# A change to a kernel

A Trainium2 kernel in raw Bass. Each change is traced through the code before it is run; then its result is given, and at the end why.

## The inputs

From the reference program:

~~~python
kernel_name = 'mk_conv_attn_hybrid_d4_conv_nhwc96_r4_de6c17'
~~~

The reference program's inputs, by name, type and shape:

~~~text
x: float32 [32, 56, 56, 24]
L0_conv_ln1_g: float32 [24]
L0_conv_ln1_b: float32 [24]
L0_conv_wq: float32 [24, 24]
L0_conv_wk: float32 [24, 24]
L0_conv_wv: float32 [24, 24]
L0_conv_wo: float32 [24, 24]
L0_conv_bo: float32 [24]
L0_conv_w1: float32 [24, 96]
L0_conv_b1: float32 [96]
L0_conv_w2: float32 [96, 24]
L0_conv_b2: float32 [24]
L0_conv_ln2_g: float32 [24]
L0_conv_ln2_b: float32 [24]
L1_conv_ln_w: float32 [24]
L1_conv_ln_b: float32 [24]
L1_conv_w_in: float32 [24, 96]
L1_conv_b_in: float32 [96]
L1_conv_conv_w: float32 [3, 3, 48, 24]
L1_conv_conv_b: float32 [24]
L2_attn_w1: float32 [48, 24]
L2_attn_bn1_gamma: float32 [48]
L2_attn_bn1_beta: float32 [48]
L2_attn_bn1_mean: float32 [48]
L2_attn_bn1_var: float32 [48]
L2_attn_r: float32 [48, 48]
L2_attn_i: float32 [48, 48]
L2_attn_rb: float32 [48]
L2_attn_ib: float32 [48]
L2_attn_w2: float32 [24, 48]
L2_attn_bn2_gamma: float32 [24]
L2_attn_bn2_beta: float32 [24]
L2_attn_bn2_mean: float32 [24]
L2_attn_bn2_var: float32 [24]
L2_ffn_W1: float32 [96, 24]
L2_ffn_b1: float32 [96]
L2_ffn_W2: float32 [24, 96]
L2_ffn_b2: float32 [24]
L3_attn_w1: float32 [48, 24]
L3_attn_bn1_gamma: float32 [48]
L3_attn_bn1_beta: float32 [48]
L3_attn_bn1_mean: float32 [48]
L3_attn_bn1_var: float32 [48]
L3_attn_r: float32 [48, 48]
L3_attn_i: float32 [48, 48]
L3_attn_rb: float32 [48]
L3_attn_ib: float32 [48]
L3_attn_w2: float32 [24, 48]
L3_attn_bn2_gamma: float32 [24]
L3_attn_bn2_beta: float32 [24]
L3_attn_bn2_mean: float32 [24]
L3_attn_bn2_var: float32 [24]
L3_ffn_W1: float32 [96, 24]
L3_ffn_b1: float32 [96]
L3_ffn_W2: float32 [24, 96]
L3_ffn_b2: float32 [24]
~~~

## The kernel

This version passes the check below. Parts that the changes do not touch are left out, as marked.

~~~python
import numpy as np
from contextlib import ExitStack
import concourse.bass as bass
from concourse import mybir
from concourse.alu_op_type import AluOpType as ALU
F32 = mybir.dt.float32
F16 = mybir.dt.float16
F8 = mybir.dt.float8e5
ACT = mybir.ActivationFunctionType
AX = mybir.AxisListType
B, HW, C = 32, 56, 24
NTOK = HW * HW
QI = 4
NQ = B // QI
RW = 32
WS, SHIFT, NH, DH = 7, 3, 3, 8
L = WS * WS
NW = HW // WS
TW = NW * L
HID = 96
HC = HID // RW
CI = 48
TR = 8
TT = TR * HW
NT = HW // TR
EPS = 1e-5
BIG = 1e30
LARGE = 3.4028234e38
AHEAD = 6
BLOCK = 64
PAIR = 2 * CI
YR = 64 + CI
VW = DH + 1
PADL = 64
STEPS = NW * NW // 2
SIDE = PADL + L
HEADS_OF = [(0, 1), (2, 0), (1, 2)]
PADW = HW + 2
KEEP = [("center", 128), ("variance", 128), ("hmask", 3), ("wo", 128),
        ("bo", 1), ("b2", 1), ("cb", 1), ("f3", 2 * HW)]
NBN = 2 * (QI * CI + 2 * RW + 1)
RAW = [("d1", 128), ("d2", 128), ("wq", 128), ("wk", 128), ("wv", 3 * QI * 2 * VW), ("w1", HC * 128),
# ... lines 43 to 48 left out
def offsets(table):
    at, out = 0, {}
    for name, n in table:
        out[name] = (at, n)
        at += n
    return out, at
KEEP_AT, KEEP_N = offsets(KEEP)
RAW_AT, RAW_N = offsets(RAW)
RAW_LOADED = RAW_AT["w2"][0]
LN_WIN1, LN_WIN2, LN_CONV, LN_FIRST = 0, 1, 2, 7
def LN_MIX(l):
    return 3 + 2 * l
def LN_FFN(l):
    return 4 + 2 * l
GROUPS, GROUP_AT = 2, [0, HW // 2]
CHUNKS = 4
CR = [HW // 2 // CHUNKS] * 2
CW = [n * HW for n in CR]
def chunk_rows(g, c):
    at = GROUP_AT[g] + CR[g] * c
    return slice(HW * at, HW * (at + CR[g]))
FFN_SLOTS = NT + 3
NP = 4
PR = HW // NP
PT = PR * HW
PH = PT // 2
def _tile_order():
    order = [(LN_WIN2, i) for i in range(NW)]
    order += [(LN_CONV, i) for i in range(NP)] + [(LN_MIX(0), i) for i in range(NP)]
    for l in range(2):
        for s in range(FFN_SLOTS):
            if s < NT:
                order.append((LN_FFN(l), s))
            if l == 0 and 0 <= s - 2 < NT:
                order.append((LN_MIX(1), s - 2))
            if l == 1 and s < NW:
                order.append((LN_WIN1, s))
    return order
LN_ORDER = _tile_order()
LN_N = len(LN_ORDER)
LN_AT = {t: k for k, t in enumerate(LN_ORDER)}
LN_AT.update({(LN_FIRST, i): i - NW for i in range(NW)})
def ln_count(q, k):
    return q * LN_N + NW + k + 1
def ln_width(which):
    return TW if which in (LN_FIRST, LN_WIN1, LN_WIN2) else TT
def in_pairs(which):
    return which in (LN_CONV, LN_MIX(0))
def two_before(k):
    return k >= 2 or -NW + 2 <= k < 0
def center_bank(k):
    which, i = LN_ORDER[k] if k >= 0 else (LN_FIRST, k + NW)
    if which == LN_FIRST:
        return 4 + i % 4
    if which == LN_WIN2:
        return 6
    assert not in_pairs(which)
    return {LN_MIX(1): 1, LN_WIN1: 1}.get(which, 0)
def variance_bank(k):
    which, i = LN_ORDER[k] if k >= 0 else (LN_FIRST, k + NW)
    if which == LN_FIRST:
        return 2 + i % 2
    assert not in_pairs(which)
    if which == LN_WIN2:
        return 7
    return {LN_MIX(1): 3, LN_WIN1: 3}.get(which, 2)
def user_before(bank, k):
    same = [j for j in range(0 if k >= 0 else -NW, k)
            if not (j >= 0 and in_pairs(LN_ORDER[j][0])) and bank(j) == bank(k)]
    return same[-1] if same else None
MLP_ORDER = [0, NW - 1] + list(range(1, NW - 1))
def rows_needed(i):
    rows = {(h - SHIFT) % HW // WS for h in range(PR * i, PR * i + PR)}
    return max(MLP_ORDER.index(w) for w in rows) + 1
def score_bank(k):
    return 2 if k < AHEAD and k % 2 else 0
def query_bank(u):
    return 6 if u else 5
def key_bank(u):
    return 7 if u else 4
def down_bank(i):
    return 6 + (i + 1) % 2
ST_H, ST_F1, ST_F2, ST_I1, ST_I2, ST_FFN = range(6)
FOLDS = 14
HALF = HW // 2 + 1
ST_STEPS = [HW // 4, CI // 4, FOLDS + 2, 2 * CI // 8, HW // 4, NT]
MIX_STEPS = sum(ST_STEPS[:ST_FFN])
LAYER_STEPS = sum(ST_STEPS)
def step_of(l, stage, j=0):
    return l * LAYER_STEPS + sum(ST_STEPS[:stage]) + j
def stage_of(n):
    n %= LAYER_STEPS
    for stage, steps in enumerate(ST_STEPS):
        if n < steps:
            return stage, n
        n -= steps
def bank_of(n):
    stage, j = stage_of(n)
    if stage in (ST_F1, ST_F2):
        return 2 * (j % 4)
    return j % 8
def step_before(n):
    stage, j = stage_of(n)
    deep = 4 if stage in (ST_F1, ST_F2) else 8
    return n - deep if j >= deep else None
def on_scalar(n):
    stage, j = stage_of(n)
    if stage == ST_F2:
        return j >= FOLDS
    return stage != ST_FFN and j % 2 == 0
def scalar_fills(n):
    return sum(on_scalar(i) for i in range(n))
def vector_fills(n):
    return n - scalar_fills(n)
FILLS = 2 * LAYER_STEPS
SC_FILLS, VE_FILLS = scalar_fills(FILLS), vector_fills(FILLS)
CHUNK = 6
def build_kernel(nc, x, keep, raw, g2, g4, out, nq=NQ):
    ctx = ExitStack()
    with ctx:
        def sb(name, shape, dt=F32):
            return ctx.enter_context(nc.sbuf_tensor(name, shape, dt))
        def sem(name):
            return ctx.enter_context(nc.semaphore(name))
# ... lines 173 to 177 left out
        f1_all = nc.dram_tensor("f1_all", (2, 121, CI * 2 * HW), F32, kind="Internal").ap()
# ... lines 179 to 207 left out
        ps = ctx.enter_context(nc.psum_tensor("ps", [128, 8, 512], F32))
        def K(name):
            at, n = KEEP_AT[name]
            return keep_sb[:, at:at + n]
        def R(name):
            at, n = RAW_AT[name]
            return area_h[:, at:at + n]
        xhc = xh[:, :].rearrange("p (w h) -> p w h", h=64)
        def part(area, at, *shape):
            n = int(np.prod(shape))
            v = area[:, at:at + n]
            if len(shape) == 2:
                v = v.rearrange("p (a b) -> p a b", b=shape[1])
            if len(shape) == 3:
                v = v.rearrange("p (a b c) -> p a b c", b=shape[1], c=shape[2])
            return v, at + n
# ... lines 224 to 239 left out
        def value_blocks(b, jj):
            base = ring[64 * jj:64 * jj + L, b, :, 32 * jj:32 * jj + 1]
            return bass.AP(base.tensor, base.offset,
                           [*base.ap[0:1], [NH * PADL, 2 * NW], [PADL + DH, NH], [1, DH]])
# ... lines 244 to 253 left out
        def zcols(a, c, m):
            at = 2 * HALF * (CI * a + c)
            return area_h[0:112, at:at + m]
# ... lines 257 to 300 left out
        half_folded = sem("back_half_clipped")
        extra, filled, sc_kept, ve_kept = (
            sem("input_pads_set"), sem("mixer_filled"), sem("mixer_kept_by_scalar"),
            sem("mixer_kept_by_vector"))
# ... lines 305 to 308 left out
        N_WIN, N_SETUP_VE = 33, 34
        block = ctx.enter_context(nc.Block())
        def pair_banks(i):
            return ps[:, 2 * i:2 * i + 2, 0:PH]
        def halves(v):
            return v.rearrange("p (c n) -> p c n", n=PH)
        @block.sync
        def _(sp):
# ... lines 317 to 319 left out
            def load(q):
                sp.dma_start(xw[:, :], x[bass.ds(q, 1), :, :].rearrange("a p n -> (a p) n")
                             ).then_inc(x_loaded, 16)
            def store(q):
                for a, b in ((0, NT - 1), (NT - 1, NT)):
                    sp.wait_ge(ffn_added, q * 2 * NT + NT + b)
                    for j in range(QI):
                        sp.dma_start(out[bass.ds(q, 1), C * j:C * j + C, TT * a:TT * b].rearrange("a p n -> (a p) n"),
                                     xs[RW * j:RW * j + C, TT * a:TT * b]).then_inc(stored, 16)
# ... lines 329 to 355 left out
            def load_transforms():
                for r in (0, 64):
                    sp.dma_start(g2_sb[r:r + HW, :, HW:3 * HW], g2[0:HW, 0:HALF, :]).then_inc(tables_loaded, 16)
                    sp.dma_start(g2_sb[r:r + HW, :, 0:HW], g2[64:64 + HW, 0:HALF, 0:HW]).then_inc(tables_loaded, 16)
                sp.wait_ge(gaps_zeroed, 1)
                for r in (0, 64):
                    for g in range(2):
                        sp.dma_start(g4_sb[r + HALF * g:r + HALF * (g + 1), :, g, :], g4[r:r + HALF, :, :]
                                     ).then_inc(tables_loaded, 16)
            def load_table(q, l):
                sp.dma_start(f1s[0:121, :, :], f1_all[l].rearrange("p (s n) -> p s n", n=2 * HW)
                             ).then_inc(table_loaded, 16)
            def write_max_rows(q):
                for t in range(NW):
                    sp.wait_ge(max_kept, q * NW + t + 1)
                    sp.wait_ge(q_masked, q * NW + t + 1)
                    for j in range(QI):
                        g, jj = j // 2, j % 2
                        sp.dma_start(
                            qm[RW * j + 28:RW * j + 29, t % 3, :, :].rearrange("p w (h n) -> p (w h) n", n=L),
                            mxt[NW * NH * g:NW * NH * g + NW * NH, t % 2, PADL * jj:PADL * jj + L]
                        ).then_inc(max_rows, 16)
            def tables(q, between):
                if q == 0:
                    sp.wait_ge(max_rows, NW * 64)
                    load_transforms()
                sp.wait_ge(attended, q * NW + NW)
                sp.wait_ge(table_stored, 2 * CI // CHUNK * 16)
                load_table(q, 0)
                sp.wait_ge(reordered, q * NW + NW)
                between()
                sp.wait_ge(filled, q * FILLS + step_of(0, ST_F2))
                load_table(q, 1)
            for q in range(nq - 1):
# ... lines 390 to 397 left out
        def _(gp):
            def zero_ring():
                gp.memset(area_z, 0.0).then_inc(pads_ready, 1)
            def zero_key_pads():
                gp.memset(qk[:, :, :, L:PADL], 0.0).then_inc(ring_ready, 1)
            def ones_in_ring():
                gp.sem_inc(passed_gp, 1)
                for jj in range(2):
                    r = slice(64 * jj, 64 * jj + L)
                    for h, c in ((0, 24), (1, 25), (2, 26), (0, 27)):
                        o = PADL * h + RW * jj + c
                        ins = gp.memset(ring[r, :, :, o:o + 1], 1.0)
                ins.then_inc(ring_ready, 1)
# ... lines 411 to 452 left out
            def input_pads():
                gp.memset(xhc[:, 1:HW, HW:64], 0.0)
                gp.memset(xhc[:, 0, HW + 1:64], 0.0)
                gp.tensor_copy(xhc[:, 0, HW:HW + 1], spike[:, :]).then_inc(extra, 1)
            def hidden_fp8(q, l):
                for i in range(NT):
                    k = l * NT + i
                    gp.wait_ge(f_relu, (q * 2 * NT + k + 1) * HC)
                    if k >= 2:
                        gp.wait_ge(f_down, q * 2 * NT + k - 1)
                    gp.sem_inc(passed_gp, 1)
                    gp.tensor_copy(hq8[:, i % 2, :, :], r16, saturate=False).then_inc(f_hid, 1)
            for q in range(nq):
# ... lines 466 to 474 left out
                for n_row, i in enumerate(MLP_ORDER):
                    gp.wait_ge(mlp_added, q * NW + n_row + 1)
                    gp.sem_inc(passed_gp, 1)
                    top = WS - SHIFT
                    rows = ((0, WS, WS * i + SHIFT),) if i < NW - 1 else (
                        (0, top, HW - top), (top, WS, 0))
                    cols = ((0, NW - 1, 0, WS, SHIFT), (NW - 1, NW, 0, top, HW - top),
# ... lines 482 to 489 left out
                input_pads()
                gp.wait_ge(filled, q * FILLS + step_of(0, ST_I1))
                gp.sem_inc(passed_gp, 1)
                input_pads()
                hidden_fp8(q, 0)
                gp.wait_ge(filled, q * FILLS + step_of(1, ST_I2))
                gp.sem_inc(passed_gp, 1)
                zero_ring()
# ... lines 498 to 505 left out
        def mixer_move(stage, j, n):
            bank = bank_of(n)
            if stage == ST_H:
                at = h1[0:121, 0:1, 4 * j:4 * j + 1]
                dst = bass.AP(at.tensor, at.offset, [*at.ap[0:1], [64, 2], [120, CI], [1, 4]])
                return dst, ps[0:121, bank, 0:4 * PAIR].rearrange("p (w a s) -> p a s w", a=2, s=CI)
            if stage == ST_F1:
                return (tt[0:120, :, :, 8 * j:8 * j + 8].rearrange("p r k (s g) -> p (r k) s g", g=2),
                        ps[0:120, bank:bank + 2, 0:TT].rearrange("p g (s n) -> p n s g", n=2 * HW))
            if stage == ST_F2:
                return (zz[j % 2][0:112, :, 0:HALF:HALF - 1].rearrange("p s k -> p k s"),
                        ps[0:112, bank, 0:2 * PAIR].rearrange("p (k s) -> p k s", k=2))
            if stage == ST_I1:
                c = 8 * (j // 2)
                return (vv[0:122, :, CI * (j % 2) + c:CI * (j % 2) + c + 8],
# ... lines 521 to 523 left out
        def folded(j, n):
            w = min(4, HALF - 2 - 4 * (j // 2))
            dst = zz[j % 2][0:112, :, 1 + 4 * (j // 2):1 + 4 * (j // 2) + w]
            src = ps[0:112, bank_of(n):bank_of(n) + 2, :].rearrange("p b (i s) -> p s (b i)", i=2)
            return dst, src[:, PAIR:2 * PAIR, 0:w], src[:, 0:PAIR, 0:w]
        @block.scalar
        def _(act):
            act.wait_ge(su_ve, 1)
            act.activation(R("var"), R("var"), ACT.Sqrt).then_inc(su_sc, 1)
            def square(q, which, i):
                k = LN_AT[which, i]
                w = ln_width(which)
                act.wait_ge(centered, ln_count(q, k))
                if two_before(k):
                    act.wait_ge(var_made, ln_count(q, k - 2))
                if in_pairs(which):
                    act.activation(halves(sq[:, k % 2, :]), pair_banks(i), ACT.Square).then_inc(squared, 1)
                    return
                act.activation(sq[:, k % 2, 0:w], ps[:, center_bank(k), 0:w], ACT.Square
                               ).then_inc(squared, 1)
            def invert(q, which, i):
# ... lines 545 to 547 left out
                if in_pairs(which):
                    w = PT
                    act.activation(halves(lv[:, k % 2, :]), pair_banks(i), ACT.Ln).then_inc(logged, 1)
                else:
                    act.activation(lv[:, k % 2, 0:w], ps[:, variance_bank(k), 0:w], ACT.Ln
                                   ).then_inc(logged, 1)
# ... lines 554 to 558 left out
            def norm(q, which):
                for i in range(NW + 1):
                    if i < NW:
                        square(q, which, i)
                    if i >= 1:
                        invert(q, which, i - 1)
# ... lines 565 to 613 left out
            def mlp(q):
                for u in range(2 * NW):
                    act.wait_ge(up_made, q * 2 * NW + u + 1)
                    if u >= 4:
                        act.wait_ge(down_made, q * NW + u // 2 - 1)
                    b = 2 * (u % 3)
                    act.activation(hid[0:HID, u % 4, :, :], ps[0:HID, b:b + 2, 0:TW], ACT.Gelu
                                   ).then_inc(geglu, 1)
# ... lines 622 to 648 left out
            def mixer(q, l):
                for st in range(ST_FFN):
                    for j in range(ST_STEPS[st]):
                        n = step_of(l, st, j)
                        if on_scalar(n):
                            act.wait_ge(filled, q * FILLS + n + 1)
                            dst, src = mixer_move(st, j, n)
                            act.activation(dst, src, ACT.Relu if st in (ST_H, ST_F2) else ACT.Copy
                                           ).then_inc(sc_kept, 1)
            def ffn(q, l):
                for s in range(FFN_SLOTS):
# ... lines 660 to 696 left out
        def _(ve):
            n_su, n_half = [0], [0]
            def su(ins):
                n_su[0] += 1
                ins.then_inc(su_ve, 1)
                ve.wait_ge(su_ve, n_su[0])
# ... lines 703 to 751 left out
            def scale(q, which, i, o, **kw):
                k = LN_AT[which, i]
                w = ln_width(which)
                ve.wait_ge(root, ln_count(q, k))
                a, b = ps[:, center_bank(k), 0:w], rs[:, k % 2, 0:w]
                if len(o.shape) == 3:
                    a, b = (v.rearrange("p (h w) -> p h w", w=o.shape[2]) for v in (a, b))
                if kw:
                    ve.sem_inc(passed_ve, 1)
                ve.tensor_tensor(o, a, b, ALU.mult, **kw).then_inc(normed, 1)
            def scale_pair(q, which, i, o):
                k = LN_AT[which, i]
                ve.wait_ge(root, ln_count(q, k))
                a, b = (v.rearrange("p (h w) -> p h w", w=HW)
                        for v in (xs[:, PT * i:PT * i + PT], rs[:, k % 2, :]))
                ve.tensor_tensor(o, a, b, ALU.mult).then_inc(normed, 1)
            def scale_conv(q, i):
                scale_pair(q, LN_CONV, i, pad[:, 1 + PR * i:1 + PR * (i + 1), 1:1 + HW])
            def scale_first(q, i):
                scale_pair(q, LN_MIX(0), i,
                           xhc[:, :, PR * i:PR * (i + 1)].rearrange("p w h -> p h w"))
            def scale_windows(q, which, i):
                scale(q, which, i, xh[:, TW * i:TW * i + TW])
            def scale_mix(q, l, i):
                scale(q, LN_MIX(l), i,
                      xhc[:, :, TR * i:TR * i + TR].rearrange("p w h -> p h w"))
# ... lines 778 to 837 left out
            def mlp(q):
                for i in range(NW):
                    ve.wait_ge(down_made, q * NW + i + 1)
                    row = MLP_ORDER[i]
                    sl = slice(TW * row, TW * row + TW)
                    ve.scalar_tensor_tensor(xw[:, sl], ps[:, down_bank(i), 0:TW], K("b2"), xw[:, sl],
                                            ALU.add, ALU.add).then_inc(mlp_added, 1)
# ... lines 845 to 861 left out
            def mixer(q, l):
                for st in range(ST_FFN):
                    for j in range(ST_STEPS[st]):
                        n = step_of(l, st, j)
                        if not on_scalar(n):
                            ve.wait_ge(filled, q * FILLS + n + 1)
                            if st == ST_F2:
                                dst, back, front = folded(j, n)
                                ve.tensor_scalar(dst, back, clip[:, 0:1], clip[:, 1:2], ALU.max, ALU.min
# ... lines 871 to 873 left out
                                ve.scalar_tensor_tensor(dst, front, 0.0, dst, ALU.max, ALU.add
                                                        ).then_inc(ve_kept, 1)
                                continue
                            dst, src = mixer_move(st, j, n)
                            if st == ST_H:
                                ins = ve.tensor_scalar(dst, src, 0.0, None, ALU.max)
                            else:
                                ins = ve.tensor_copy(dst, src)
                            ins.then_inc(ve_kept, 1)
            def ffn(q, l):
                o = l * (HC + 1)
                for s in range(FFN_SLOTS):
                    if s < NT:
                        n = step_of(l, ST_FFN, s)
                        ve.wait_ge(filled, q * FILLS + n + 1)
                        sl = slice(TT * s, TT * s + TT)
                        ve.scalar_tensor_tensor(xs[:, sl], ps[:, 7, 0:TT], bn_bias[:, l:l + 1],
                                                xs[:, sl], ALU.add, ALU.add).then_inc(ve_kept, 1)
                    if 0 <= s - 1 < NT:
                        scale(q, LN_FFN(l), s - 1, xq8[:, TT * (s - 1):TT * s], saturate=False)
# ... lines 894 to 930 left out
        def _(pe):
            def mm(o, a, b, start=True, stop=True):
                return pe.matmul(o, a, b, start=start, stop=stop)
            def blocks(bank, w, still, moving):
                for o in range(0, 128, BLOCK):
                    r = slice(o, o + BLOCK)
                    ins = mm(ps[r, bank, 0:w], still[r, r], moving[r, :])
                return ins
# ... lines 939 to 942 left out
            mm(ps[:, 1, 0:HC * 128], R("d2"), R("w1")).then_inc(su_pe, 1)
            mm(ps[0:CI, 1, HC * 128:HC * 128 + RW], R("win")[0:RW, :], R("d3")[0:RW, :]).then_inc(su_pe, 1)
            def conv_weights():
                pe.wait_ge(su_ve, N_WIN)
                mm(ps[:, 0, 0:9 * RW], R("d1")[0:CI, :], R("conv")[0:CI, :]).then_inc(su_pe, 1)
            def keep_busy(bank, n):
                for _ in range(n):
                    mm(ps[:, bank, 0:TT], K("center"), keep_sb[:, 0:TT])
            def center(q, which, i, src):
                k = LN_AT[which, i]
                w = ln_width(which)
                before = user_before(center_bank, k)
                if before is not None:
                    pe.wait_ge(normed, ln_count(q, before))
                blocks(center_bank(k), w, K("center"), src[:, w * i:w * i + w]).then_inc(centered, 1)
            def variance(q, which, i):
                k = LN_AT[which, i]
                w = ln_width(which)
                before = user_before(variance_bank, k)
                pe.wait_ge(squared, ln_count(q, k))
                if before is not None:
                    pe.wait_ge(logged, ln_count(q, before))
                blocks(variance_bank(k), w, K("variance"), sq[:, k % 2, 0:w]).then_inc(var_made, 1)
            def norm(q, which):
                for i in range(-2, NW):
                    if i == 1:
                        conv_weights()
                    if i + 2 < NW:
                        center(q, which, i + 2, xw)
                    if i >= 0:
                        variance(q, which, i)
                pe.wait_ge(su_ve, N_SETUP_VE)
                mm(ps[:, 0, 0:9 * RW], K("center"), wconv.rearrange("p t n -> p (t n)")).then_inc(su_pe, 1)
                mm(ps[:, 1, 0:2 * QI * CI], K("center"), mix1.rearrange("p l n -> p (l n)")).then_inc(su_pe, 1)
                pe.wait_ge(pads_ready, 3)
            def first_keys(q):
                xt = xh[:, 0:TW]
                blocks(key_bank(0), TW, wk, xt).then_inc(k_made, 1)
                blocks(query_bank(0), TW, wq, xt).then_inc(q_made, 1)
            def window_attention(q):
                def quadrants(bank, still, moving, w, dst):
                    for j in range(QI):
                        g, jj = j // 2, j % 2
                        r = slice(RW * j, RW * j + RW)
                        ins = mm(ps[PADL * jj:PADL * jj + PADL, bank + g, dst:dst + NH * L],
                                 still[r, w, :], moving[r, w, :])
                    return ins
                if q >= 1:
                    keep_busy(2, 3)
                pe.wait_ge(normed, q * LN_N + NW)
                if q == 0:
                    pe.wait_ge(su_ve, N_SETUP_VE + 2)
                pe.wait_ge(ring_ready, 2 * q + 2)
                if q >= 1:
                    pe.wait_ge(f_out, q * 2 * NT)
                for n in range(-8, STEPS + 4):
                    t, dw = n // 4, n % 4
                    k = n + AHEAD
                    if 0 <= k < STEPS:
                        u = k // 4
                        if k % 4 == 0:
                            pe.wait_ge(q_kept, q * NW + u + 1)
                            pe.wait_ge(k_masked, q * NW + u + 1)
                        if k > AHEAD:
                            pe.wait_ge(maxed, q * STEPS + k)
                        elif k >= 2:
                            pe.wait_ge(maxed, q * STEPS + k - 1)
                        pe.sem_inc(passed_pe, 1)
                        for i in range(2):
                            ins = quadrants(score_bank(k), qs[:, u % 2], km[:, u % 2], 2 * (k % 4) + i, NH * L * i)
                        ins.then_inc(scored, 1)
                    if 0 <= n < STEPS:
                        if dw == 0:
                            pe.wait_ge(max_rows, q * NW * 64 + 64 * t + 64)
                        if n >= 1:
                            pe.wait_ge(exped, q * STEPS + n)
                        else:
                            pe.wait_ge(maxed, q * STEPS + AHEAD)
                        pe.sem_inc(passed_pe, 1)
                        for i in range(2):
                            ins = quadrants(2, ks[:, t % 3], qm[:, t % 3], 2 * dw + i, NH * L * i)
                        ins.then_inc(cross, 1)
                    k = n - 1
                    if 0 <= k < STEPS:
                        u = k // 4
                        pe.wait_ge(exped, q * STEPS + k + 1)
                        if k % 4 == 0:
                            pe.wait_ge(v_kept, q * NW + u + 1)
                            if u >= 1:
                                pe.wait_ge(out_kept, q * NW + u)
                        for i in range(2):
                            w = 2 * (k % 4) + i
                            for h in range(NH):
                                for g in range(2):
                                    o = NH * L * i + L * h
                                    ins = mm(ps[PADL * g:PADL * g + PADL, 4, L * w:L * w + L],
                                             ring[0:SIDE, u % 2, 2 * w + g, PADL * h:PADL * h + PADL],
                                             pt[0:SIDE, k % 2, g, o:o + L], start=h == 0, stop=h == NH - 1)
                        ins.then_inc(weighed, 1)
                    if dw == 0 and 1 <= t + 2 < NW:
                        u = t + 2
                        xt = xh[:, TW * u:TW * u + TW]
                        if u >= 2:
                            pe.wait_ge(v_kept, q * NW + u - 1)
                        if t >= 3:
                            pe.wait_ge(logged, ln_count(q, LN_AT[LN_WIN2, t - 3]))
                        blocks(7, TW, wk, xt).then_inc(k_made, 1)
                        if u >= 2:
                            pe.wait_ge(max_kept, q * NW + u - 1)
                        if t >= 3:
                            pe.wait_ge(normed, ln_count(q, LN_AT[LN_WIN2, t - 3]))
                        blocks(6, TW, wq, xt).then_inc(q_made, 1)
                    if dw == 1 and 0 <= t - 1 < NW:
                        pe.wait_ge(out_kept, q * NW + t)
                        if t - 1 >= 1:
                            pe.wait_ge(attended, q * NW + t - 1)
                        blocks(5, TW, spread, osb[:, (t - 1) % 2, :]).then_inc(sum_spread, 1)
                    if dw == 1 and 0 <= t + 1 < NW:
                        u = t + 1
                        pe.wait_ge(k_kept, q * NW + min(u + 2, NW))
                        for w in range(NW):
                            for jj in range(2):
                                ins = mm(ps[PADL * jj:PADL * jj + L, 7, 2 * C * w:2 * C * w + 2 * C],
                                         xh[:, TW * u + L * w:TW * u + L * w + L], wv[:, jj, :])
                        ins.then_inc(v_made, 1)
                        pe.wait_ge(q_kept, q * NW + min(u + 2, NW))
                        pe.wait_ge(maxed, q * STEPS + 4 * u + 4)
                        mm(ps[0:2 * NW * NH, 6, 0:SIDE], mx[0:SIDE, u % 2, :], ident[0:SIDE, 0:SIDE]
                           ).then_inc(max_turned, 1)
                    if dw == 3 and 0 <= t - 1 < NW:
                        pe.wait_ge(out_normed, q * NW + t)
                        blocks(5, TW, K("wo"), osn[:, (t - 1) % 2, :]).then_inc(projected, 1)
                    if dw == 2 and 0 <= t - 2 < NW:
                        pe.wait_ge(attended, q * NW + t - 1)
                        if t + 1 < NW:
                            pe.wait_ge(max_kept, q * NW + t + 2)
                        center(q, LN_WIN2, t - 2, xw)
                    if dw == 3 and 0 <= t - 2 < NW:
                        if t + 1 < NW:
                            pe.wait_ge(v_kept, q * NW + t + 2)
                        variance(q, LN_WIN2, t - 2)
            def mlp(q):
                pe.wait_ge(w2_loaded, 16 * HC)
                for i in range(NW + 1):
                    if i < NW:
                        row = MLP_ORDER[i]
                        if i == 1:
                            keep_busy(4, 1)
                            pe.wait_ge(attended, q * NW + NW)
                            center(q, LN_WIN2, NW - 1, xw)
                            variance(q, LN_WIN2, NW - 1)
                            keep_busy(5, 2)
                        pe.wait_ge(normed, ln_count(q, LN_AT[LN_WIN2, row]))
                        for p in range(2):
                            u = 2 * i + p
                            if u >= 3:
                                pe.wait_ge(geglu, q * 2 * NW + u - 2)
                            pe.sem_inc(passed_pe, 1)
                            for jj in range(2):
                                r = slice(64 * p + RW * jj, 64 * p + RW * jj + RW)
                                ins = mm(ps[0:HID, 2 * (u % 3) + jj, 0:TW], w1[r, :],
                                         xh[r, TW * row:TW * row + TW])
                            ins.then_inc(up_made, 1)
                    if i >= 1:
                        i1 = i - 1
                        if i1 >= 2:
                            pe.wait_ge(mlp_added, q * NW + i1 - 1)
                        pe.wait_ge(geglu, q * 2 * NW + 2 * i1 + 2)
                        pe.sem_inc(passed_pe, 1)
                        for j in range(QI):
                            ins = mm(ps[RW * j:RW * j + RW, down_bank(i1), 0:TW], w2[:, :],
                                     hid[0:HID, (2 * i1 + j // 2) % 4, j % 2, :])
                        ins.then_inc(down_made, 1)
            def conv(q):
                def center_pair(which, i):
                    for p in range(2):
                        r = slice(64 * p, 64 * p + 64)
                        for c in range(2):
                            at = PT * i + PH * c
                            ins = mm(ps[64 * c:64 * c + 64, 2 * i + p, 0:PH], K("center")[r, r], xs[r, at:at + PH])
                    ins.then_inc(centered, 1)
                def variance_pair(which, i):
                    k = LN_AT[which, i]
                    pe.wait_ge(squared, ln_count(q, k))
                    for c in range(2):
                        r = slice(64 * c, 64 * c + 64)
                        for p in range(2):
                            ins = mm(ps[64 * p:64 * p + 64, 2 * i + c, 0:PH], K("variance")[r, r],
                                     sq[r, k % 2, PH * p:PH * p + PH])
                    ins.then_inc(var_made, 1)
                def center_conv(i):
                    pe.wait_ge(reordered, q * NW + rows_needed(i))
                    center_pair(LN_CONV, i)
                def tap(g, n):
                    dy, dx = n // 3, n % 3
                    pe.sem_inc(passed_pe, 1)
                    for c in range(CHUNKS):
                        h = GROUP_AT[g] + CR[g] * c + dy
                        for j in range(QI):
                            r = slice(RW * j, RW * j + RW)
                            ins = mm(ps[RW * c:RW * c + RW, 4 * g + j, 0:CW[g]].rearrange("p (h w) -> p h w", w=HW),
                                     wconv[r, n, :], pad[r, h:h + CR[g], dx:dx + HW], start=n == 0, stop=n == 8)
                    return ins
                def move(g):
                    pe.wait_ge(silued, (q * GROUPS + g + 1) * 2)
                    pe.sem_inc(passed_pe, 1)
                    for c in range(CHUNKS):
                        r = slice(RW * c, RW * c + RW)
                        for j in range(QI):
                            ins = mm(ps[RW * j:RW * j + RW, 4 * g + c, 0:CW[g]], ident[r, r], yc[g][r, j, :])
                        ins.then_inc(conv_moved, 1)
                def center_mix(i):
                    pe.wait_ge(conv_added, q * GROUPS * CHUNKS + max(CHUNKS, 2 * i + 2))
                    center_pair(LN_MIX(0), i)
                center_conv(0)
                center_conv(1)
                variance_pair(LN_CONV, 0)
                center_conv(2)
                variance_pair(LN_CONV, 1)
                pe.wait_ge(mlp_added, q * NW + NW)
                center_conv(3)
                pe.wait_ge(logged, ln_count(q, LN_AT[LN_CONV, 0]))
                keep_busy(0, 3)
                pe.wait_ge(border, q + 1)
                pe.wait_ge(normed, ln_count(q, LN_AT[LN_CONV, 1]))
                tap(0, 0)
                variance_pair(LN_CONV, 2)
                tap(0, 1)
                tap(0, 2)
                variance_pair(LN_CONV, 3)
                for n in range(3, 9):
                    if n == 6:
                        pe.wait_ge(normed, ln_count(q, LN_AT[LN_CONV, 2]))
                    ins = tap(0, n)
                ins.then_inc(conved, 1)
                pe.wait_ge(normed, ln_count(q, LN_AT[LN_CONV, 3]))
                for n in range(6):
                    tap(1, n)
                move(0)
                for n in range(6, 9):
                    ins = tap(1, n)
                ins.then_inc(conved, 1)
                center_mix(0)
                keep_busy(2, 3)
                center_mix(1)
                variance_pair(LN_MIX(0), 0)
                move(1)
                variance_pair(LN_MIX(0), 1)
                center_mix(2)
                center_mix(3)
                variance_pair(LN_MIX(0), 2)
                variance_pair(LN_MIX(0), 3)
            def mixer(q, l):
                def bank_free(n):
                    k = step_before(n)
                    if k is not None:
                        if on_scalar(k):
                            pe.wait_ge(sc_kept, q * SC_FILLS + scalar_fills(k + 1))
                        else:
                            pe.wait_ge(ve_kept, q * VE_FILLS + vector_fills(k + 1))
                def all_kept(n):
                    if scalar_fills(n):
                        pe.wait_ge(sc_kept, q * SC_FILLS + scalar_fills(n))
                    pe.wait_ge(ve_kept, q * VE_FILLS + vector_fills(n))
                f3 = K("f3").rearrange("p (r n) -> p r n", r=2)
                if l == 0:
                    pe.wait_ge(normed, ln_count(q, LN_AT[LN_MIX(0), 0]))
                keep_busy(5 if l else 1, 2 if l else 4)
                pe.wait_ge(normed, ln_count(q, LN_AT[LN_MIX(l), NT - 1 if l else NP - 1]))
                pe.wait_ge(extra, q * 2 + l + 1)
                for j in range(ST_STEPS[ST_H]):
                    n = step_of(l, ST_H, j)
                    bank_free(n)
                    pe.sem_inc(passed_pe, 1)
                    for i in range(4):
                        w = 4 * j + i
                        for g in range(2):
                            r = slice(64 * g, 64 * g + 64)
                            ins = mm(ps[r, bank_of(n), PAIR * i:PAIR * i + PAIR],
                                     xhc[r, w, :], mix1[r, l, PAIR * g:PAIR * g + PAIR])
                    ins.then_inc(filled, 1)
                all_kept(step_of(l, ST_F1))
                pe.wait_ge(table_loaded, q * 32 + l * 16 + 16)
                for j in range(ST_STEPS[ST_F1]):
                    n = step_of(l, ST_F1, j)
                    bank_free(n)
                    pe.sem_inc(passed_pe, 1)
                    for i in range(4):
                        c, o = 4 * j + i, 2 * HW * i
                        for g in range(2):
                            r = slice(64 * g, 64 * g + HW + 1)
                            ins = mm(ps[0:120, bank_of(n) + g, o:o + 2 * HW], h1[r, c, :], f1s[r, c, :])
                    ins.then_inc(filled, 1)
                all_kept(step_of(l, ST_F2))
                pe.wait_ge(tables_loaded, 16 * 8)
                def spectrum(k1, bank, o, moving):
                    for r in range(2):
                        for a in range(2):
                            rows = slice(64 * a, 64 * a + HW)
                            b = tt[rows, r, k1:HW - k1 + 1:HW - 2 * k1, :] if moving == 2 else tt[rows, r, k1, :]
                            ins = mm(ps[0:112, bank + 2 * a, o:o + moving * PAIR],
                                     g2_sb[rows, k1, HW - HW * r:3 * HW - HW * r], b, start=r == 0, stop=r == 1)
                            if r == 1:
                                yield ins
                for j in range(0, FOLDS, 2):
                    n = step_of(l, ST_F2, j)
                    bank_free(n)
                    bank_free(n + 1)
                    pe.sem_inc(passed_pe, 1)
                    last = min(4, HALF - 2 - 2 * j) - 1
                    for i in range(last + 1):
                        for ins in spectrum(2 * j + 1 + i, bank_of(n) + i // 2, 256 * (i % 2), 2):
                            if i == last:
                                ins.then_inc(filled, 1)
                n = step_of(l, ST_F2, FOLDS)
                bank_free(n)
                bank_free(n + 1)
                pe.sem_inc(passed_pe, 1)
                for ins in spectrum(0, bank_of(n), 0, 1):
                    pass
                for ins in spectrum(HALF - 1, bank_of(n), PAIR, 1):
                    ins.then_inc(filled, 1)
                all_kept(step_of(l, ST_I1))
                for j in range(ST_STEPS[ST_I1]):
                    n = step_of(l, ST_I1, j)
                    bank_free(n)
                    pe.sem_inc(passed_pe, 1)
                    for i in range(8):
                        c, o = 8 * (j // 2) + i, HW * i
                        mm(ps[0:64, bank_of(n), o:o + HW], zcols(j % 2, c, 64), f3[0:112, 0, :])
                        ins = mm(ps[64:122, bank_of(n), o:o + HW], zcols(j % 2, c, 2 * HALF), f3[0:112, 1, :])
                    ins.then_inc(filled, 1)
                all_kept(step_of(l, ST_I2))
                for j in range(ST_STEPS[ST_I2]):
                    n = step_of(l, ST_I2, j)
                    bank_free(n)
                    pe.sem_inc(passed_pe, 1)
                    for i in range(4):
                        n2, o = 4 * j + i, 2 * HW * i
                        b = g4_sb[:, n2, :, :].rearrange("p g h -> p (g h)")
                        mm(ps[0:64, bank_of(n), o:o + 2 * HW], vv[0:122, n2, 0:64], b)
                        ins = mm(ps[64:YR, bank_of(n), o:o + 2 * HW], vv[0:122, n2, CI:PAIR], b)
                    ins.then_inc(filled, 1)
                all_kept(step_of(l, ST_FFN))
            def ffn(q, l):
                for s in range(FFN_SLOTS):
                    if 0 <= s - 1 < NT:
                        variance(q, LN_FFN(l), s - 1)
                    if s < NT:
                        if s >= 3:
                            pe.wait_ge(f_out, q * 2 * NT + l * NT + s - 2)
                        elif s >= 1:
                            pe.wait_ge(ve_kept, q * VE_FILLS + vector_fills(step_of(l, ST_FFN, s)))
                        for g in range(2):
                            for a in range(2):
                                o = 64 * g + RW * a
                                ins = mm(ps[o:o + RW, 7, 0:TT], mix2[:, l, RW * a:RW * a + RW],
                                         yy[0:YR, g, TT * s:TT * s + TT])
                        ins.then_inc(filled, 1)
                    if l == 1 and s == NT + 1 and q + 1 < nq:
                        pe.wait_ge(normed, ln_count(q, LN_AT[LN_WIN1, 0]))
                        pe.wait_ge(f_half, (q + 1) * 2 * NT * HC)
                        first_keys(q + 1)
                    if l == 0 and 0 <= s - 3 < NT:
                        variance(q, LN_MIX(1), s - 3)
                    if l == 1 and 0 <= s - 1 < NW:
                        variance(q, LN_WIN1, s - 1)
                    if 0 <= s - 2 < NT:
                        i = s - 2
                        k = q * 2 * NT + l * NT + i
                        if s < NT:
                            pe.wait_ge(ve_kept, q * VE_FILLS + vector_fills(step_of(l, ST_FFN, s) + 1))
                        else:
                            pe.wait_ge(f_out, k)
                        pe.wait_ge(f_hid, k + 1)
                        pe.sem_inc(passed_pe, 1)
                        for m in range(HC):
                            ins = mm(ps[:, 7, 0:TT], ffn2[:, l, m, :], hq8[:, i % 2, m, :],
                                     start=m == 0, stop=m == HC - 1)
                        ins.then_inc(f_down, 1)
                    if 0 <= s - 1 < NT:
                        i = s - 1
                        k = q * 2 * NT + l * NT + i
                        if i == 0:
                            keep_busy(4, 2)
                        pe.wait_ge(normed, ln_count(q, LN_AT[LN_FFN(l), i]))
                        for m in range(HC):
                            if i >= 1:
                                pe.wait_ge(f_half, (k - 1) * HC + m + 1)
                            pe.sem_inc(passed_pe, 1)
                            mm(ps[:, 4 + m, 0:TT], ffn1[:, l, m, :], xq8[:, TT * i:TT * i + TT]
                               ).then_inc(f_up, 1)
                    if s < NT:
                        pe.wait_ge(ve_kept, q * VE_FILLS + vector_fills(step_of(l, ST_FFN, s) + 1))
                        center(q, LN_FFN(l), s, xs)
                    if l == 0 and s > NT:
                        keep_busy(4, 1)
                    if l == 0 and 0 <= s - 2 < NT:
                        pe.wait_ge(ffn_added, q * 2 * NT + s - 1)
                        center(q, LN_MIX(1), s - 2, xs)
                    if l == 1 and s < NW:
                        if s == 0:
                            pe.wait_ge(x_loaded, q * 16 + 32)
                        center(q, LN_WIN1, s, xw)
            pe.wait_ge(x_loaded, 16)
            norm(0, LN_FIRST)
            pe.wait_ge(normed, NW)
            first_keys(0)
            for q in range(nq):
                window_attention(q)
                mlp(q)
                conv(q)
                for l in range(2):
                    mixer(q, l)
                    ffn(q, l)
def _pack(table, parts):
    at, n = offsets(table)
    a = np.zeros((128, n), np.float32)
    for name, (o, w) in at.items():
        p = parts[name]
        a[:p.shape[0], o:o + w] = p.reshape(p.shape[0], w)
    return a
def _blocks(a, rows, cols, cw):
    o = np.zeros((QI, RW, a.shape[1], QI, cw), np.float32)
    for j in range(QI):
        o[j, :rows, :, j, :cols] = a[:rows, :, :cols]
    return o.reshape(QI * RW, a.shape[1], QI * cw)
def _column(v, n=QI):
    o = np.zeros((n, RW), np.float32)
    o[:, :C] = v
    return o.reshape(-1, 1)
def _gain(g, b):
    o = np.zeros((RW, RW), np.float32)
    o[range(RW), range(RW)] = 1
    o[range(C), range(C)] = g
    o[:C, 28] = b
    return o
def _constants():
    c = {}
    m = np.eye(RW)
    m[:C, :C] -= 1.0 / C
    c["center"] = np.kron(np.eye(QI), m)
    m = np.zeros((RW, RW))
    m[:C, :C] = 1.0 / C
    m[28, :C] = EPS
    m[28, C:] = 1.0
    c["variance"] = np.kron(np.eye(QI), m)
    c["istack"] = np.tile(np.eye(L), (2, 1))
    c["ident"] = np.eye(2 * L)
    p = np.arange(128)
    c["qmask"] = (p[:, None] // RW % 2 == np.arange(2)).astype(float)
    c["hmask"] = ((p[:, None] % RW // DH == np.arange(NH)) | (p[:, None] % RW >= C)).astype(float)
    half = (p[:2 * L, None] // L == np.arange(2)).astype(float)
    c["half"] = half
    c["vmask"] = np.repeat(half, VW, axis=1)
    a = 2 * np.pi * np.outer(np.arange(HW), np.arange(HW)) / HW
    c["f1"] = np.stack([np.r_[np.cos(a), np.sin(a)], np.r_[-np.sin(a), np.cos(a)]], 1)
    c["f3"] = np.stack([np.r_[np.cos(a), -np.sin(a)], np.r_[np.sin(a), np.cos(a)]], 1)
    w, k1, k2 = np.ogrid[:HW, :HW, :HW]
    a = 2 * np.pi * (w * (k1 + HW * k2) % NTOK) / NTOK
    g2 = np.zeros((120, HW, 2, HW))
    g2[:HW, :, 0], g2[64:, :, 0] = np.cos(a) / HW, np.sin(a) / HW
    g2[:HW, :, 1], g2[64:, :, 1] = -np.sin(a) / HW, np.cos(a) / HW
    g2[HW, :, 0], g2[HW + 1, :, 1] = 1, 1
    k1, n2, n1 = np.ogrid[:HW, :HW, :HW]
    a = 2 * np.pi * (k1 * (n2 + HW * n1) % NTOK) / NTOK
    g4 = np.zeros((120, HW, HW))
    g4[:HW], g4[64:] = np.cos(a) / HW, -np.sin(a) / HW
    m28 = np.zeros((QI, RW, QI, CI))
    m28[range(QI), 28, range(QI)] = 1
    c["m28"] = m28.reshape(128, -1)
    c["block"] = (p[:, None] // RW == np.arange(QI)).astype(float)
    f = lambda v: np.asarray(v, np.float32)
    return {k: f(v) for k, v in c.items()}, f(g2.reshape(120, HW, 2 * HW)), f(g4)
def kernel(**inputs):
    import concourse.bacc as bacc
    from concourse.bass_utils import run_bass_kernel_spmd as run
    a = {k: np.asarray(v) for k, v in inputs.items()}
    c, g2, g4 = _constants()
    p = dict(c)
    x = np.roll(a["x"], (-SHIFT, -SHIFT), (1, 2)).reshape(NQ, QI, NW, WS, NW, WS, C)
    xa = np.zeros((NQ, QI, RW, NW, NW, WS, WS), np.float32)
    xa[:, :, :C] = x.transpose(0, 1, 6, 2, 4, 3, 5)
    region = np.zeros((NW, WS), int)
    region[-1, WS - SHIFT:] = 1
    group = 2 * region[:, None, :, None] + region[None, :, None, :]
    for f in range(4):
        xa[:, :, C + f] = group == f
    xa[:, :, 28] = 1
    xa = xa.reshape(NQ, 128, NTOK)
    d1 = _gain(a["L0_conv_ln1_g"], a["L0_conv_ln1_b"])
    d2 = _gain(a["L0_conv_ln2_g"], a["L0_conv_ln2_b"])
    p["d1"], p["d2"] = (np.ascontiguousarray(_blocks(d[:, None, :], RW, RW, RW)) for d in (d1, d2))
    wq, wk, wo = (np.zeros((RW, 1, RW), np.float32) for _ in range(3))
    wq[:C, 0, :C], wk[:C, 0, :C], wo[:C, 0, :C] = (a["L0_conv_" + n] for n in ("wq", "wk", "wo"))
    for f in range(4):
        for h in range(4):
            wq[C + f, 0, C + h] = f == h
            wk[C + f, 0, C + h] = 0.0 if f == h else -BIG
    p["wq"], p["wk"], p["wo"] = (_blocks(w, RW, RW, RW) for w in (wq, wk, wo))
    wv = np.zeros((RW, 3, 2, VW), np.float32)
    for t, heads in enumerate(HEADS_OF):
        for u, h in enumerate(heads):
            wv[:C, t, u, :DH] = a["L0_conv_wv"][:, DH * h:DH * h + DH]
            wv[28, t, u, DH] = 1
    p["wv"] = _blocks(wv.reshape(RW, 3, 2 * VW), RW, 2 * VW, 2 * VW)
    w1 = np.zeros((RW, HC, RW), np.float32)
    w1[:C] = a["L0_conv_w1"].reshape(C, HC, RW)
    w1[28] = a["L0_conv_b1"].reshape(HC, RW)
    p["w1"] = _blocks(w1, RW, RW, RW)
    p["w2"] = _blocks(a["L0_conv_w2"].reshape(HC, RW, C).transpose(1, 0, 2), RW, C, RW)
    p["bo"], p["b2"] = _column(a["L0_conv_bo"]), _column(a["L0_conv_b2"])
    win = np.zeros((RW, CI), np.float32)
    win[:C], win[28] = a["L1_conv_w_in"][:, :CI], a["L1_conv_b_in"][:CI]
    p["win"], p["d3"] = win, _gain(a["L1_conv_ln_w"], a["L1_conv_ln_b"])
    conv = np.zeros((CI, 9, RW), np.float32)
    conv[:, :, :C] = a["L1_conv_conv_w"].reshape(9, CI, C).transpose(1, 0, 2)
    p["conv"], p["cb"] = conv, _column(a["L1_conv_conv_b"])
    for n, fill in (("gamma", 0), ("beta", 0), ("mean", 0), ("var", 1)):
        v = np.full((128, NBN), fill, np.float32)
        for l in range(2):
            bn = "L%d_attn_bn%%d_%s" % (l + 2, n)
            v[:, l * QI * CI:(l + 1) * QI * CI] = np.tile(a[bn % 1], QI)
            o = 2 * QI * CI + l * 2 * RW
            for j in range(2):
                v[:, o + RW * j:o + RW * j + C] = a[bn % 2]
            v[:, NBN - 2 + l].reshape(QI, RW)[:, :C] = a[bn % 2]
        p[n] = v
    fb = np.zeros((128, 2, HC + 1), np.float32)
    for l in range(2):
# ... lines 1473 to 1481 left out
        p[f"R{l}"] = np.tile(np.repeat(np.stack([rd, idg]), HW, axis=0), (1, 2))
# ... lines 1483 to 1487 left out
        fb[:, l, :HC] = np.tile(a[t + "b1"].reshape(HC, RW).T, (QI, 1))
# ... lines 1489 to 1492 left out
    args = [nc.dram_tensor(n, v.shape, F32, kind="ExternalInput").ap() for n, v in arrays.items()]
    args.append(nc.dram_tensor("y_out", (NQ, QI * C, NTOK), F32, kind="ExternalOutput").ap())
# ... lines 1495 to 1499 left out
~~~

## The check

Each version is built for the chip and then run in the instruction-level simulator with its race detector on. The run must end, and the outputs must be finite and agree with the reference within bounds. A version can fail by a data race, a semaphore race, a deadlock, NaN or inf, wrong values, a read of memory that it has not written, or a refusal by the build. The simulator fills memory that was never written with NaN and refuses most reads of bytes that still belong to an earlier tile.

## Change 1, to the kernel above

~~~diff
--- before.py
+++ after.py
@@ -1070,6 +1070,8 @@
                         mm(ps[0:2 * NW * NH, 6, 0:SIDE], mx[0:SIDE, u % 2, :], ident[0:SIDE, 0:SIDE]
                            ).then_inc(max_turned, 1)
                     if dw == 3 and 0 <= t - 1 < NW:
+                        if t == NW:
+                            keep_busy(4, 1)
                         pe.wait_ge(out_normed, q * NW + t)
                         blocks(5, TW, K("wo"), osn[:, (t - 1) % 2, :]).then_inc(projected, 1)
                     if dw == 2 and 0 <= t - 2 < NW:
@@ -1233,6 +1235,12 @@
                             r = slice(64 * g, 64 * g + HW + 1)
                             ins = mm(ps[0:120, bank_of(n) + g, o:o + 2 * HW], h1[r, c, :], f1s[r, c, :])
                     ins.then_inc(filled, 1)
+                early = step_of(l, ST_F1, ST_STEPS[ST_F1] - 4)
+                if on_scalar(early):
+                    pe.wait_ge(sc_kept, q * SC_FILLS + scalar_fills(early + 1))
+                else:
+                    pe.wait_ge(ve_kept, q * VE_FILLS + vector_fills(early + 1))
+                keep_busy(bank_of(early), 1)
                 all_kept(step_of(l, ST_F2))
                 pe.wait_ge(tables_loaded, 16 * 8)
                 def spectrum(k1, bank, o, moving):
@@ -1262,6 +1270,7 @@
                     pass
                 for ins in spectrum(HALF - 1, bank_of(n), PAIR, 1):
                     ins.then_inc(filled, 1)
+                keep_busy(5, 1)
                 all_kept(step_of(l, ST_I1))
                 for j in range(ST_STEPS[ST_I1]):
                     n = step_of(l, ST_I1, j)
@@ -1335,8 +1344,8 @@
                     if s < NT:
                         pe.wait_ge(ve_kept, q * VE_FILLS + vector_fills(step_of(l, ST_FFN, s) + 1))
                         center(q, LN_FFN(l), s, xs)
-                    if l == 0 and s > NT:
-                        keep_busy(4, 1)
+                    if l == 0 and s >= NT:
+                        keep_busy(0, 1)
                     if l == 0 and 0 <= s - 2 < NT:
                         pe.wait_ge(ffn_added, q * 2 * NT + s - 1)
                         center(q, LN_MIX(1), s - 2, xs)
~~~

### Trace

**Step 1. Inventory.**
- Hunk 1, `window_attention`: at `dw == 3` and `t == NW`, one `keep_busy(4, 1)` goes before the wait on `out_normed`. It writes `ps[:, 4, 0:448]` and reads `keep_sb`.
- Hunk 2, `mixer`, after the F1 loop: a new wait on `sc_kept` or `ve_kept` for step `early`, then `keep_busy(bank_of(early), 1)`.
- Hunk 3, `mixer`, after the last F2 spectra: `keep_busy(5, 1)` before `all_kept(step_of(l, ST_I1))`.
- Hunk 4, `ffn` with l = 0: `keep_busy(4, 1)` at s > 7 becomes `keep_busy(0, 1)` at s >= 7.

**Step 2. Operands of the added matmul.** `mm(ps[:, bank, 0:TT], K("center"), keep_sb[:, 0:TT])` has TT = 8 * 56 = 448 fp32, or 1792 bytes, inside one 2 KiB bank. KEEP_N is 128+128+3+128+1+1+1+112 = 502, so columns 0:448 exist. Stationary and moving operands are in SBUF and the output in PSUM, as TensorE needs. Are the moving columns written by the earliest new use, at the end of q = 0's attention? `K("center")`, `K("variance")` and `K("wo")` have been read by then, covering all but `hmask` and columns 387:448. Those hold `bo`, `b2`, `cb` and the start of `f3`. The lines that load the table are left out. The old `keep_busy(4, 1)` of `mlp` at i = 1 reads the same range shortly after, and no printed wait between the two names a load of this table: `w2_loaded` is for w2, the rest are attention, LN and GELU counts. No printed line makes the earlier read unsafe.

**Step 3. Hunk 1, when it runs.** HW = 56 and WS = 7 give NW = 8 and STEPS = 32; n runs from -8 to 35. For n = 3 (t = 0) the outer test is false; for n = 19 (t = 4) the inner one is false; for n = 35 (t = 8, dw = 3) both hold. It is one call per q.

**Step 4. Who still reads bank 4 at n = 35?** The last `weighed` group has k = 31, issued at n = 32. At n = 33 PE executes `pe.wait_ge(out_kept, q * NW + t)` with t = 8, hence u = 7 has been taken out. The same semaphore is the guard for overwriting bank 4 at the start of every u >= 1: `pe.wait_ge(out_kept, q * NW + u)`. A hidden later reader of bank 4 would therefore already collide with u + 1's products. Spread and projection use bank 5. `first_keys` put keys in bank 4, but `k_kept` was waited for in the value steps. The accumulation groups are closed by `stop=h == NH - 1`, so clearing written bits breaks no partial sum. This access is closed by the n = 33 wait.

**Step 5. What follows in bank 4?** `mlp` writes banks 0 to 3 for u = 0 and 1, then `keep_busy(4, 1)` and u = 2 in banks 4 and 5, all from PE. The Trainium skill's tensor engine page says matmuls start and complete in program order, so the dummy result lands before `up_made` for u = 2.

**Step 6. Hunk 2, numbers.** ST_STEPS[ST_F1] = 48 // 4 = 12, so `early` is j = 8. `bank_of` gives 2 * (8 % 4) = 0. `on_scalar` is true as 8 is even and the stage is F1. The wait is `sc_kept >= q * SC_FILLS + scalar_fills(early + 1)`, which includes step 8 itself. Steps 9, 10 and 11 hold banks 2-3, 4-5 and 6-7.

**Step 7. Can another engine still be in bank 0?** F1 steps 0, 4 and 8 own banks 0 and 1, all moved by ScalarE. Step 8's single activation from `mixer_move` reads `ps[0:120, bank:bank + 2, ...]` and increments `sc_kept`, so the count covers both banks. ST_H readers, VectorE ones included, were drained by `all_kept(step_of(l, ST_F1))`. VectorE may still be reading step 9 or 11, in banks 2-3 or 6-7. Step 8 was filled before the new wait and its `filled` increment is on an already issued matmul. ScalarE needs nothing later from PE to perform it, so no cycle arises. The wait is weaker than the following `all_kept`, and only ScalarE's printed mixer moves increment this counter, in order. F2's first pair then writes bank 0 from PE after the dummy.

**Step 8. Hunk 3, F2's banks.** HALF = 29, FOLDS = 14. The pair j = 8 uses banks 0 to 3, j = 10 uses 4-5 (step 10) and 6-7 (step 11), and j = 12 uses 0 to 3. The closing steps 14 and 15 have bank 4 and bank 6: `spectrum(0, bank_of(n), 0, 1)` and the one at offset PAIR = 96 write only 4 and 4 + 2. Is bank 5 still being folded? `bank_free(14)` finds `step_before` = step 10, on VectorE, and waits for `ve_kept` through it. The fold's increment of that counter is on the second instruction, `scalar_tensor_tensor(dst, front, 0.0, dst, ...)`. The lines between the halves are left out, but that same count already guards overwriting step 10's banks.

**Step 9. Does the last ScalarE move span bank 5?** Its source is `ps[0:112, bank, 0:2 * PAIR]`, a single bank index, with 192 columns: bank 4 for step 14 and bank 6 for step 15. VectorE may be folding steps 12 and 13 in banks 0 to 3. Bank 5 has no reader. I1 step 5 writes it later, after `all_kept`, from the same queue.

**Step 10. Hunk 4, first trip.** NT = 7 and FFN_SLOTS = 10, so it runs at s = 7, 8 and 9. Bank 0 is `center_bank` of LN_FFN. Its last tile is i = 6, centered at s = 6, read by ScalarE's square and VectorE's `scale`. At s = 7 PE first runs `variance(q, LN_FFN(l), 6)`, which waits for `squared`. It then runs the up projection with `pe.wait_ge(normed, ln_count(q, LN_AT[LN_FFN(l), i]))`, i = 6. The dummy stands after this block, so both readers are done.

**Step 11. Could `normed` reach that count by another tile?** LN_ORDER in slot s lists (FFN, s), then (MIX1, s - 2). For i = 6 this places MIX1 tiles 0 to 3 before it and MIX1 4 after it. The existing `center` of each next FFN tile relies on the same count through `user_before`.

**Step 12. Later trips and neighbours.** At s = 8 and 9 live banks are 1 (MIX1 center), 3 (MIX1 variance) and 7 (down). Bank 0 has no user until mixer 1's ST_H on PE. The accumulating pair in bank 7 is not interrupted, nor cleared, by a start in bank 0. The old dummy in bank 4 carried no semaphore, so its removal takes away no wait.

**Step 13. Weighing.** No added matmul increments a semaphore and no output buffer receives its result. The riskiest access is bank 5 after F2, where VectorE folds may still run; `bank_free(n)` for step 14, waiting for step 10, closes it. Bank 0 at s = 7 is closed by the `normed` wait for i = 6. No fault was found, and the forecast is that the version passes.

Verdict before the run: it passes the check (chance of passing: 94 in 100).

### Result

The version passed the check.

## Why change 1 passed

A near version failed with a data race:

~~~text
PsumBankConflict: PSUM bank conflict (core 0): PE WRITE(ps) and the earlier Activation READ(ps) both use PSUM bank 0, partitions 0-31, and nothing orders them: the earlier instruction is Activation instruction #193 and engine PE is only synchronized with Activation instructions through #192.
Prior Instruction I-2320 : ACT Activation wait:S[mixer_filled]>=23 out=[dt.float32@area_ty_set+64:[[12096, 120], [96, 112], [1, 8]]] in=[dt.float32@ps_set:[[4096, 120], [1, 112], [112, 4], [512, 2]], 0, 1, 0] func=ActivationFunctionType.Copy  update:S[mixer_kept_by_scalar]++1
[cut]
~~~

From that version to this one:

~~~diff
--- before.py
+++ after.py
@@ -1236,6 +1236,10 @@
                             ins = mm(ps[0:120, bank_of(n) + g, o:o + 2 * HW], h1[r, c, :], f1s[r, c, :])
                     ins.then_inc(filled, 1)
-                bank_free(step_of(l, ST_F2, 0))
-                keep_busy(bank_of(step_of(l, ST_F2, 0)), 1)
+                early = step_of(l, ST_F1, ST_STEPS[ST_F1] - 4)
+                if on_scalar(early):
+                    pe.wait_ge(sc_kept, q * SC_FILLS + scalar_fills(early + 1))
+                else:
+                    pe.wait_ge(ve_kept, q * VE_FILLS + vector_fills(early + 1))
+                keep_busy(bank_of(early), 1)
                 all_kept(step_of(l, ST_F2))
                 pe.wait_ge(tables_loaded, 16 * 8)
@@ -1267,6 +1271,5 @@
                 for ins in spectrum(HALF - 1, bank_of(n), PAIR, 1):
                     ins.then_inc(filled, 1)
-                bank_free(step_of(l, ST_I1, 0))
-                keep_busy(bank_of(step_of(l, ST_I1, 0)), 1)
+                keep_busy(5, 1)
                 all_kept(step_of(l, ST_I1))
                 for j in range(ST_STEPS[ST_I1]):
~~~

The easiest place to break is the dummy matmul after the F1 loop. It writes bank 0 across all 128 partitions, and without a wait that counts F1 step 8 ScalarE may still be reading that bank.

That step is n = 14 + 8 = 22, so its move waits for `filled` at 23. The near version's message names exactly that activation, `wait:S[mixer_filled]>=23`, reading two banks (`[512, 2]`). PE was ordered only through Activation instruction #192; the read is #193.

The near version did call `bank_free(step_of(l, ST_F2, 0))`. But `step_before` returns `n - deep if j >= deep else None`, and at j = 0 this is None, so no wait was emitted. The passing version waits with `pe.wait_ge(sc_kept, q * SC_FILLS + scalar_fills(early + 1))`, which includes step 8.

The second near call, for `ST_I1` step 0, is equally empty, while VectorE may still fold F2 steps 12 and 13 in banks 0 to 3 (not run: the simulator stopped earlier). Here the dummy goes to bank 5, whose last reader, F2 step 10, `bank_free` has waited for at step 14.

The rule is in the message and in the Trainium skill's PSUM page: two engines must not use one bank and quadrant at once, and the hardware does not arbitrate.

The trace in hindsight. Steps 6 and 7 decided it: they place F1 step 8 in bank 0 on ScalarE and show that the new wait counts it. Steps 8 and 9 do the same for bank 5.

Step 12 is false in "The accumulating pair in bank 7": `for m in range(HC)` with HC = 96 // 32 = 3 makes a group of three matmuls. The conclusion stands, since that group is in another bank.

Step 2 is also slightly false where it lists GELU counts among the waits between the new dummy and the `keep_busy(4, 1)` of `mlp`: `geglu` is first waited for after that call, since u is only 0 and 1 at i = 0. Its conclusion does not rest on this.

Step 2 leans on the left-out load lines, and step 8 on the left-out lines between the fold's halves. The pass settles these doubts for the simulator only.

To carry over. When a dummy matmul is added at a stage boundary, find the last reader of its PSUM bank in the previous stage and check that the wait covers that reader. A helper such as `bank_free` may emit nothing for a stage's first steps.
